# A change to a kernel

A Trainium2 kernel in raw Bass. Each change is traced through the code before it is run; then its result is given, and at the end why.

## The inputs

From the reference program:

~~~python
kernel_name = 'mk_conv_seq_d2_conv_nhwc256_r4_bc0e19'
~~~

The reference program's inputs, by name, type and shape:

~~~text
x: float32 [16, 56, 56, 64]
L0_conv_gamma: float32 [64]
L0_conv_beta: float32 [64]
L1_conv_n1_g: float32 [64]
L1_conv_n1_b: float32 [64]
L1_conv_n2_g: float32 [64]
L1_conv_n2_b: float32 [64]
L1_conv_w1: float32 [2, 8, 8, 8]
L1_conv_b1: float32 [2, 8, 8]
L1_conv_w2: float32 [2, 8, 8, 8]
L1_conv_b2: float32 [2, 8, 8]
L1_conv_mw1: float32 [64, 256]
L1_conv_mb1: float32 [256]
L1_conv_mw2: float32 [256, 64]
L1_conv_mb2: float32 [64]
~~~

## The kernel

This version passes the check below. Parts that the changes do not touch are left out, as marked.

~~~python
from contextlib import ExitStack
import numpy as np
import concourse.bass as bass
from concourse import mybir
F32 = mybir.dt.float32
ALU = mybir.AluOpType
ACT = mybir.ActivationFunctionType
AX_X = mybir.AxisListType.X
B, H, W, C = 16, 56, 56, 64
N_TOK = B * H * W
NB = 8
BS = C // NB
HID = 4 * C
KF = H // 2 + 1
PAIRS = B // 2
ROWS = 2 * H
FREE = W * C
WP = W // 2
CH = C // 2
KR = 2 * KF
KHP = (KF + 1) // 2
SPEC = KF * KF
EPS_COV, EPS_LN, LAM = 1e-3, 1e-5, 0.01
QH = HID // 4
SLICES = 7
SW = W // SLICES
S1, S2, L1, L2, INVW, TR, FIN, B_CHUNKS = 0, 8, 16, 24, 32, 40, 56, 64
A_CHUNKS, C_CHUNKS = 14, 42
RING_A, RING_B, RING_C = 2, 4, 2
B_ACT, B_DVE = 40, 24
C_ACT = 35
def b_reader(k):
    if k < L2:
        return "act", k + 1
    if k < INVW:
        return "dve", k - L2 + 1
    if k < TR:
        return "act", 24 + k - INVW + 1
    if k < FIN:
        j = k - TR
        return ("act", 32 + j // 2 + 1) if j % 2 == 0 else ("dve", 8 + j // 2 + 1)
    return "dve", 16 + k - FIN + 1
def c_reader(k):
    if k == 0:
        return "act", 1
    s, j = (k - 1) // 6, (k - 1) % 6
    if s == SLICES - 1:
        return ("act", 1 + 5 * s + j + 1) if j < 4 else ("dve", SLICES)
    return ("act", 1 + 5 * s + j + 1) if j < 5 else ("dve", s + 1)
CONST_COLS = {"f1": 2 * KR, "f2": 4 * KF, "invw": 2 * 224, "invh": ROWS, "mask1": 128, "mask2": 128,
              "halves": 128, "below": C, "ident": 128, "pilot": 128}
PARAM_COLS = {"w1": 256, "w2": 256, "mw1": 4 * 128, "mw2": 4 * 128, "beta": C, "g1": C, "b1": C, "mb2": C,
              "fb2": 256, "gamma": 1, "g2": 1, "b2": 1, "fb1": 2, "mb1": 4}
def offsets(cols):
    at, out = 0, {}
    for name, n in cols.items():
        out[name] = (at, at + n)
        at += n
    return out, at
def build(nc, x, consts, params, out):
    c_at, c_n = offsets(CONST_COLS)
    p_at, p_n = offsets(PARAM_COLS)
    x_v = x.rearrange("(t b) h w c -> t (b h) (w c)", b=2)
    out_v = out.rearrange("(t b) h w c -> t (b h) (w c)", b=2)
    with ExitStack() as ctx:
        def sb(name, shape):
            return ctx.enter_context(nc.sbuf_tensor(name, shape, F32))
        def sem(name):
            return ctx.enter_context(nc.semaphore(name))
        cst = sb("cst", [128, c_n])
        prm = sb("prm", [128, p_n])
        def cc(name, rows=128):
            return cst[0:rows, c_at[name][0]:c_at[name][1]]
        def pp(name, rows=128):
            return prm[0:rows, p_at[name][0]:p_at[name][1]]
        ident = cc("ident")
        wy = sb("wy", [128, 128])
        w1s = sb("w1s", [128, 256])
        w2s = sb("w2s", [128, 256])
        mw1m = sb("mw1m", [128, 512])
        mw1s = sb("mw1s", [128, 512])
        mw2s = sb("mw2s", [128, 512])
        lo = sb("lo", [128, 256])
        hi = sb("hi", [128, 256])
        hbias = sb("hbias", [128, 4])
        negm = sb("negm", [128, 1])
        nhalf = sb("nhalf", [128, W])
        CW = 130
        xin = sb("xin", [ROWS, FREE])
        ybuf = sb("ybuf", [ROWS, FREE])
        hbuf = sb("hbuf", [ROWS, WP * CW])
        rbuf = sb("rbuf", [ROWS, WP * CW])
        fbuf = sb("fbuf", [ROWS, FREE])
        n2 = sb("n2", [ROWS, FREE])
        xT = sb("xT", [128, WP * ROWS])
        u_r = sb("u_r", [128, CH * 2 * KR])
        p_y = sb("p_y", [128, KHP * 256])
        o_g = sb("o_g", [128, FREE])
        n2T = sb("n2T", [128, 4 * ROWS])
        hid = sb("hid", [128, 4, 4 * ROWS])
        oslice = sb("oslice", [ROWS, 2, SW * C])
        clip = sb("clip", [128, 2, 512])
        stats = sb("stats", [ROWS, W, 6])
        small = sb("small", [ROWS, 8, W])
        psum = ctx.enter_context(nc.psum_tensor("psum", [128, 8, 512], F32))
        s_cst, s_prm, s_x0, s_x1 = sem("s_cst"), sem("s_prm"), sem("s_x0"), sem("s_x1")
        s_ones, s_pilot, s_pilot_sb = sem("s_ones"), sem("s_pilot"), sem("s_pilot_sb")
        s_cent, s_gram = sem("s_cent"), sem("s_gram")
        s_dve, s_pe, s_pool = sem("s_dve"), sem("s_pe"), sem("s_pool")
        gram = psum[:, 0, 0:CW]
        pil = psum[:, 1, 0:C]
        row_ps = psum[0:1, 2, 0:C]
        outer_ps = psum[0:C, 3, 0:C]
        mcol_ps = psum[:, 4, 0:1]
        rowk_ps = [psum[0:C, 5 + j, 0:C + 1] for j in range(2)]
        wt_ps = psum[0:C, 7, 0:C]
        hb_ps = psum[:, 4, 8:12]
        pilot = sb("pilot", [128, C])
        gtmp = sb("gtmp", [C, C + 2])
        elim = sb("elim", [C, 2 * C])
        mult = sb("mult", [C, 4])
        rowd = sb("rowd", [1, 4 * C])
        scol = sb("scol", [C, 4])
        ediag = sb("ediag", [C, C])
        DV_COV = 10
        DV_DIAG = DV_COV + 3 * (C - 1) + 2
        DV_W = DV_DIAG + 2
        with nc.Block() as block:
# ... lines 129 to 131 left out
            @block.sync
            def _(sp):
                sp.dma_start(xin[:], x_v[0]).then_inc(s_x0, 16)
                sp.dma_start(cst[:], consts).then_inc(s_cst, 16)
                sp.dma_start(ybuf[:], x_v[1]).then_inc(s_x1, 16)
                sp.dma_start(prm[:], params).then_inc(s_prm, 16)
                with sp.Fori(1, PAIRS // 2) as i:
                    for j in range(2):
                        sp.wait_ge(s_cent, 2 * i - 1 + j)
                        sp.dma_start(xbuf[j][:], x_v[bass.ds(2 * i + j, 1)].rearrange("o p f -> (o p) f")).then_inc(s_x[j], 16)
            @block.gpsimd
            def _(pool):
                for t in cent:
                    nc.gpsimd.memset(t[:].rearrange("p (w k) -> p w k", k=CW)[:, :, 2 * C:CW], 1.0).then_inc(s_ones, 1)
                nc.gpsimd.memset(nhalf[:], -0.5).then_inc(s_ones, 1)
                nc.gpsimd.memset(wy[:], 0.0).then_inc(s_ones, 1)
                nc.gpsimd.memset(o_g[:], 0.0).then_inc(s_ones, 1)
                nc.gpsimd.memset(u_r[:, KR * W:], 0.0).then_inc(s_ones, 1)
                pool.wait_ge(s_dve, DV_DIAG)
                pool.wait_ge(s_ones, 6)
                nc.gpsimd.tensor_tensor(scol[:, 2:3], scol[:, 1:2], nhalf[0:C, 0:1], ALU.pow).then_inc(s_pool, 1)
            @block.vector
            def _(dve):
                count = [0]
                def link(ins, wait=True):
                    ins.then_inc(s_dve, 1)
                    count[0] += 1
                    if wait:
                        dve.wait_ge(s_dve, count[0])
                dve.wait_ge(s_pilot, 1)
                nc.vector.tensor_copy(pilot[:], pil).then_inc(s_pilot_sb, 1)
                dve.wait_ge(s_pilot_sb, 1)
                dve.wait_ge(s_ones, 2)
                def centre(j, x_count, cent_count):
                    dve.wait_ge(s_x[j], x_count)
                    if cent_count is not None:
                        dve.wait_ge(s_gram, cent_count)
                    nc.vector.tensor_tensor(
                        cent[j][:].rearrange("p (w k) -> p w k", k=CW)[:, :, 0:2 * C].rearrange("p w (t c) -> p w t c", t=2),
                        xbuf[j][:].rearrange("p (w t c) -> p w t c", t=2, c=C),
                        pilot[0:ROWS, :].unsqueeze(1).unsqueeze(1).broadcast_to((ROWS, WP, 2, C)),
                        ALU.subtract).then_inc(s_cent, 1)
                for j in range(2):
                    centre(j, 16, None)
                with dve.Fori(1, PAIRS // 2) as i:
                    for j in range(2):
                        centre(j, 16 * i + 16, 2 * i - 1 + j)
                dve.wait_ge(s_gram, PAIRS)
                link(nc.vector.tensor_copy(gtmp[:], gram[C:2 * C, C:CW]))
                link(nc.vector.tensor_tensor(gtmp[:, 0:C], gram[0:C, 0:C], gtmp[:, 0:C], ALU.add))
# ... lines 182 to 207 left out
                dve.wait_ge(s_pool, 1)
                dve.wait_ge(s_prm, 16)
                link(nc.vector.tensor_tensor(scol[:, 3:4], scol[:, 2:3], pp("gamma", C), ALU.mult))
                link(nc.vector.tensor_scalar(ediag[:], elim[:, C:2 * C], scol[:, 3:4], None, ALU.mult))
                dve.wait_ge(s_pe, 3 + C - 1 + 1)
                link(nc.vector.tensor_copy(wy[0:C, 0:C], wt_ps))
                link(nc.vector.tensor_copy(wy[C:2 * C, C:2 * C], wt_ps))
                link(nc.vector.tensor_copy(negm[:], mcol_ps))
                for t, src, mask in ((w1s, "w1", "mask1"), (w2s, "w2", "mask2")):
                    for h in range(2):
                        link(nc.vector.tensor_tensor(t[:, 128 * h:128 * h + 128],
                                                     pp(src)[:, 128 * h:128 * h + 128], cc(mask), ALU.mult))
                for t, src in ((mw1m, "mw1"), (mw2s, "mw2")):
                    for q in range(4):
                        link(nc.vector.tensor_tensor(t[:, 128 * q:128 * q + 128],
                                                     pp(src)[:, 128 * q:128 * q + 128], cc("halves"), ALU.mult))
                link(nc.vector.tensor_scalar(mw1s[:], mw1m[:], pp("g2"), None, ALU.mult))
                link(nc.vector.tensor_scalar(lo[:], pp("fb2"), -1.0, -LAM, ALU.mult, ALU.add))
                link(nc.vector.tensor_scalar(hi[:], pp("fb2"), -1.0, LAM, ALU.mult, ALU.add))
                dve.wait_ge(s_pe, 3 + C - 1 + 2)
                link(nc.vector.tensor_tensor(hbias[:], hb_ps, pp("mb1"), ALU.add))
            @block.tensor
            def _(pe):
                pe.wait_ge(s_cst, 16)
                pe.wait_ge(s_x0, 16)
                nc.tensor.matmul(pil, cc("pilot", ROWS), xin[:, 0:C], start=True, stop=True).then_inc(s_pilot, 1)
                def gram_tile(j, count, first):
                    pe.wait_ge(s_cent, count)
                    for w in range(WP):
                        last = nc.tensor.matmul(gram, cent[j][:, w * CW:w * CW + 2 * C], cent[j][:, w * CW:w * CW + CW],
                                                start=(first and w == 0), stop=False, skip_group_check=True)
                    last.then_inc(s_gram, 1)
                gram_tile(0, 1, True)
                gram_tile(1, 2, False)
                with pe.Fori(1, PAIRS // 2) as i:
                    for j in range(2):
                        gram_tile(j, 2 * i + 1 + j, False)
                pe.wait_ge(s_dve, 3)
                nc.tensor.matmul(row_ps, gtmp[:, C:C + 1], ident[0:C, 0:C], start=True, stop=True).then_inc(s_pe, 1)
                pe.wait_ge(s_dve, 4)
                nc.tensor.matmul(outer_ps, rowd[:, 0:C], rowd[:, 0:C], start=True, stop=True).then_inc(s_pe, 1)
                pe.wait_ge(s_dve, 6)
                nc.tensor.matmul(mcol_ps, rowd[:, 2 * C:4 * C], ident[0:1, 0:1], start=True, stop=True).then_inc(s_pe, 1)
                for k in range(C - 1):
                    pe.wait_ge(s_dve, DV_COV + 3 * k)
                    nc.tensor.matmul(rowk_ps[k % 2], ident[0:C, k:k + 1].broadcast_to((C, C)), elim[:, k:k + C + 1],
                                     start=True, stop=True).then_inc(s_pe, 1)
                pe.wait_ge(s_dve, DV_W)
                nc.tensor.transpose(wt_ps, ediag[:], ident[0:C, 0:C]).then_inc(s_pe, 1)
                pe.wait_ge(s_dve, DV_W + 3 + 4 + 4)
                for q in range(4):
                    last = nc.tensor.matmul(hb_ps[:, q:q + 1], mw1m[:, 128 * q:128 * q + 128], pp("b2"),
                                            start=True, stop=True)
                last.then_inc(s_pe, 1)
        x_in, pe_a, pe_b, pe_c = sem("x_in"), sem("pe_a"), sem("pe_b"), sem("pe_c")
        a_act, a_dve = sem("a_act"), sem("a_dve")
        b_act, b_dve = sem("b_act"), sem("b_dve")
        c_act, c_dve = sem("c_act"), sem("c_dve")
        var_ready = [sem("var1_ready"), sem("var2_ready")]
        rstd_ready = [sem("rstd1_ready"), sem("rstd2_ready")]
        ln_step = [sem("ln1_step"), sem("ln2_step")]
        norm_step = [sem("norm1_step"), sem("norm2_step")]
        shrink_step = sem("shrink_step")
        n1_ready, h_step, h_ready, r_ready = sem("n1_ready"), sem("h_step"), sem("h_ready"), sem("r_ready")
        n2_ready, f_biased = sem("n2_ready"), sem("f_biased")
        stored = [sem("stored0"), sem("stored1")]
        ring_a = [psum[:, j, :] for j in range(RING_A)]
        ring_b = [psum[:, RING_A + j, :] for j in range(RING_B)]
        ring_c = [psum[:, RING_A + RING_B + j, :] for j in range(RING_C)]
        u_v = u_r[0:ROWS, :].rearrange("p (m j) -> p m j", j=CH)
        r_v = u_r[:, 0:KF * 112]
# ... lines 279 to 284 left out
        def bc(ap2, n):
            return ap2.unsqueeze(2).broadcast_to((ROWS, n, C))
        def row(name, n):
            return pp(name, ROWS).unsqueeze(1).broadcast_to((ROWS, n, C))
        def turn_copy(copy, k):
            w0, n = TURN_W[k]
            t = ring_b[k % RING_B][0:KR, 0:n * 128].rearrange("p (w b c) -> p b w c", b=2, c=C)
            g = o_g[:].rearrange("p (w c) -> p w c", c=C)
            for b in range(2):
                last = copy(g[C * b:C * b + KR, w0:w0 + n, :], t[:, b])
            return last
        with nc.Block() as block:
            @block.sync
            def _(sp):
                def load(p):
                    src = x_v[p] if isinstance(p, int) else x_v[bass.ds(p, 1)].rearrange("o p f -> (o p) f")
                    sp.dma_start(xin[:], src).then_inc(x_in, 16)
                def store(p, s):
                    sp.wait_ge(c_dve, p * SLICES + s + 1)
                    o = out_v[p] if isinstance(p, int) else out_v[bass.ds(p, 1)].rearrange("o p f -> (o p) f")
                    sp.dma_start(o[:, s * SW * C:(s + 1) * SW * C], oslice[:, s % 2, :]).then_inc(stored[s % 2], 16)
                load(0)
                sp.wait_ge(pe_a, 7)
                load(1)
                sp.wait_ge(pe_a, A_CHUNKS + 7)
                load(2)
                with sp.Fori(1, PAIRS - 2) as i:
                    sp.wait_ge(pe_a, (i + 1) * A_CHUNKS + 7)
                    load(i + 2)
                    for s in range(SLICES):
                        store(i - 1, s)
                for p in range(PAIRS - 3, PAIRS):
                    for s in range(SLICES):
                        store(p, s)
                sp.wait_ge(stored[0], 16 * 4 * PAIRS)
                sp.wait_ge(stored[1], 16 * 3 * PAIRS)
            @block.tensor
            def _(pe):
# ... lines 323 to 336 left out
                def free_c(i, k):
                    j = k - RING_C
                    if j < 0:
                        if isinstance(i, int) and i == 0:
                            return ring_c[k % RING_C]
                        who, n = c_reader(j + C_CHUNKS)
                        i = i - 1
                    else:
                        who, n = c_reader(j)
                    if who == "act":
                        pe.wait_ge(c_act, i * C_ACT + n)
                    else:
                        pe.wait_ge(c_dve, i * SLICES + n)
                    return ring_c[k % RING_C]
                def transpose_x(i):
                    pe.wait_ge(x_in, 16 * i + 16)
                    for k in range(7):
                        if k >= RING_A:
                            pe.wait_ge(a_act, i * 7 + k - RING_A + 1)
                        elif not isinstance(i, int) or i > 0:
                            pe.wait_ge(a_dve, i * 7 - RING_A + k + 1)
                        t = ring_a[k % RING_A]
                        for j in range(4):
                            w = 4 * k + j
                            last = nc.tensor.transpose(t[:, j * ROWS:(j + 1) * ROWS], xin[:, w * 128:w * 128 + 128],
                                                       ident[0:ROWS, 0:ROWS])
                        last.then_inc(pe_a, 1)
# ... lines 364 to 374 left out
                def dft_h(i):
                    pe.wait_ge(h_ready, i + 1)
                    for k in range(8):
                        t = free_b(i, S1 + k)
                        for j in range(4):
                            last = nc.tensor.matmul(t[0:ROWS, j * 2 * KR:(j + 1) * 2 * KR], h_w[:, :, 4 * k + j],
                                                    cc("f1", ROWS), start=True, stop=True)
                        last.then_inc(pe_b, 1)
                def dft_w(i):
                    pe.wait_ge(b_act, i * B_ACT + S1 + 8)
                    for k in range(8):
                        t = free_b(i, S2 + k)
                        for j in range(min(4, KF - 4 * k)):
                            last = nc.tensor.matmul(t[:, j * 4 * KF:(j + 1) * 4 * KF], u_r[0:ROWS, (4 * k + j) * 128:(4 * k + j + 1) * 128],
                                                    cc("f2", ROWS), start=True, stop=True)
                        last.then_inc(pe_b, 1)
                def layer_1(i):
                    pe.wait_ge(b_act, i * B_ACT + S2 + 8)
                    for k in range(8):
                        half, b, part = k // 4, k // 2 % 2, k % 2
                        t = free_b(i, L1 + k)
                        a, z = L1_PARTS[part]
                        nc.tensor.matmul(t[:, 0:(z - a) * KF], w1s[:, 128 * half:128 * half + 128],
                                         p_v[:, b, half, a:z, :].rearrange("p k w -> p (k w)"),
                                         start=True, stop=True).then_inc(pe_b, 1)
                def layer_2(i, half):
                    pe.wait_ge(b_act, i * B_ACT + L1 + 4 * half + 4)
# ... lines 402 to 423 left out
                def turn(i, ks):
                    pe.wait_ge(b_act, i * B_ACT + 32)
                    for k in ks:
                        t = free_b(i, TR + k)
                        w0, n = TURN_W[k]
                        for j in range(n):
                            w = w0 + j
                            last = nc.tensor.transpose(t[0:TURN_M, j * 128:j * 128 + 128],
                                                       u_r[:, w:w + W * (TURN_M - 1) + 1:W], ident)
                        last.then_inc(pe_b, 1)
                def inv_h(i):
                    for k in range(8):
                        pe.wait_ge(b_act, i * B_ACT + 32 + k + 1)
                        pe.wait_ge(b_dve, i * B_DVE + 8 + k + 1)
                        t = free_b(i, FIN + k)
                        nc.tensor.matmul(t[0:ROWS, 0:7 * C], cc("invh", GR), o_g[0:GR, k * 7 * C:(k + 1) * 7 * C],
                                         start=True, stop=True).then_inc(pe_b, 1)
                def transpose_n(i, s):
                    k = 0 if s == 0 else 5 + 6 * (s - 1)
                    if s == 0:
                        pe.wait_ge(n2_ready, 2 * i + 1)
                    if s == 3:
                        pe.wait_ge(n2_ready, 2 * i + 2)
                    t = free_c(i, k)
                    for j in range(4):
                        w = 4 * s + j
                        last = nc.tensor.transpose(t[:, j * ROWS:(j + 1) * ROWS], n2[:, w * 128:w * 128 + 128],
                                                   ident[0:ROWS, 0:ROWS])
                    last.then_inc(pe_c, 1)
                def mlp(i, s):
                    pe.wait_ge(c_act, i * C_ACT + (1 if s == 0 else 5 * s + 1))
                    for q in range(4):
                        t = free_c(i, 1 + 6 * s + q)
                        nc.tensor.matmul(t[:, 0:4 * ROWS], mw1s[:, 128 * q:128 * q + 128], n2T[:],
                                         start=True, stop=True).then_inc(pe_c, 1)
                    if s < SLICES - 1:
                        transpose_n(i, s + 1)
                    k = 6 + 6 * s if s < SLICES - 1 else C_CHUNKS - 1
                    t = free_c(i, k)
                    pe.wait_ge(c_act, i * C_ACT + 1 + 5 * s + 4)
                    for j in range(4):
                        for q in range(4):
                            last = nc.tensor.matmul(t[0:ROWS, j * 128:j * 128 + 128], hid[:, q, j * ROWS:(j + 1) * ROWS],
                                                    mw2s[:, 128 * q:128 * q + 128], start=(q == 0), stop=(q == 3))
                    last.then_inc(pe_c, 1)
                def step(i, ahead, behind):
                    dft_h(i)
                    if ahead:
                        transpose_x(i + 1)
                    dft_w(i)
                    layer_1(i)
                    if ahead:
                        whiten(i + 1)
                    if behind:
                        transpose_n(i - 1, 0)
                        mlp(i - 1, 0)
                    layer_2(i, 0)
                    if behind:
                        mlp(i - 1, 1)
                    layer_2(i, 1)
                    if behind:
                        mlp(i - 1, 2)
                    inv_w(i, range(0, 4))
                    if behind:
                        mlp(i - 1, 3)
                    inv_w(i, range(4, 8))
                    if behind:
                        mlp(i - 1, 4)
                    turn(i, range(0, 8))
                    if behind:
                        mlp(i - 1, 5)
                    turn(i, range(8, 16))
                    if behind:
                        mlp(i - 1, 6)
                    inv_h(i)
# ... lines 499 to 508 left out
            def _(act):
                def ev_x(i):
                    for k in range(7):
                        act.wait_ge(pe_a, i * A_CHUNKS + k + 1)
                        nc.scalar.activation(xT[:, k * 4 * ROWS:(k + 1) * 4 * ROWS], ring_a[k % RING_A][:, 0:4 * ROWS],
                                             ACT.Identity, bias=negm[:]).then_inc(a_act, 1)
                def ev_dft_h(i):
                    for k in range(8):
                        act.wait_ge(pe_b, i * B_CHUNKS + S1 + k + 1)
                        nc.scalar.copy(u_v[:, :, 4 * k:4 * k + 4],
                                       ring_b[k % RING_B][0:ROWS, 0:8 * KR].rearrange("p (j m) -> p m j", j=4)
                                       ).then_inc(b_act, 1)
                def ev_dft_w(i):
                    for k in range(8):
                        act.wait_ge(pe_b, i * B_CHUNKS + S2 + k + 1)
                        n = min(4, KF - 4 * k)
                        t = ring_b[k % RING_B][:, 0:n * 4 * KF].rearrange("p (k s h w) -> p s h k w", s=2, h=2, w=KF)
# ... lines 526 to 530 left out
                def ev_layer_1(i):
                    for k in range(8):
                        half, b, part = k // 4, k // 2 % 2, k % 2
                        act.wait_ge(pe_b, i * B_CHUNKS + L1 + k + 1)
                        a, z = L1_PARTS[part]
                        t = ring_b[k % RING_B][:, 0:(z - a) * KF]
# ... lines 537 to 542 left out
                def ev_inv_w(i, ks):
                    for k in ks:
                        act.wait_ge(pe_b, i * B_CHUNKS + INVW + k + 1)
                        n = min(4, KF - 4 * k) * 112
                        nc.scalar.copy(r_v[:, k * 448:k * 448 + n], ring_b[k % RING_B][:, 0:n]).then_inc(b_act, 1)
                def ev_turn(i, ks):
                    for k in ks:
                        act.wait_ge(pe_b, i * B_CHUNKS + TR + k + 1)
                        turn_copy(nc.scalar.copy, k).then_inc(b_act, 1)
                def ev_n2(i, s):
                    k = 0 if s == 0 else 5 + 6 * (s - 1)
                    act.wait_ge(pe_c, i * C_CHUNKS + k + 1)
                    nc.scalar.copy(n2T[:], ring_c[k % RING_C][:, 0:4 * ROWS]).then_inc(c_act, 1)
                def gelu(i, s):
                    for q in range(4):
                        k = 1 + 6 * s + q
                        act.wait_ge(pe_c, i * C_CHUNKS + k + 1)
                        nc.scalar.activation(hid[:, q, :], ring_c[k % RING_C][:, 0:4 * ROWS], ACT.Gelu,
                                             bias=hbias[:, q:q + 1]).then_inc(c_act, 1)
                    if s < SLICES - 1:
                        ev_n2(i, s + 1)
                def step(i, ahead, behind):
                    ev_dft_h(i)
                    if ahead:
                        ev_x(i + 1)
                    ev_dft_w(i)
                    ev_layer_1(i)
                    if behind:
                        ev_n2(i - 1, 0)
                        gelu(i - 1, 0)
                        gelu(i - 1, 1)
                        gelu(i - 1, 2)
                    ev_inv_w(i, range(0, 4))
                    if behind:
                        gelu(i - 1, 3)
                    ev_inv_w(i, range(4, 8))
                    if behind:
                        gelu(i - 1, 4)
                    ev_turn(i, range(0, 8, 2))
                    if behind:
                        gelu(i - 1, 5)
                    ev_turn(i, range(8, 16, 2))
                    if behind:
                        gelu(i - 1, 6)
# ... lines 587 to 595 left out
            def _(dve):
                def moments(src, i, ln):
                    at, count = 4 * ln, [0]
                    def link(ins):
                        ins.then_inc(ln_step[ln], 1)
                        count[0] += 1
                        dve.wait_ge(ln_step[ln], i * 7 + count[0])
# ... lines 603 to 610 left out
                    link(nc.vector.scalar_tensor_tensor(var, var, 1.0 / C, dev, ALU.mult, ALU.add))
                    nc.vector.tensor_scalar(var, var, EPS_LN, None, ALU.add).then_inc(var_ready[ln], 1)
                    link(nc.vector.tensor_tensor(mean, me, mo, ALU.add))
                    link(nc.vector.tensor_scalar(mean, mean, 0.5, None, ALU.mult))
                def normalise(src, dst, i, ln, k):
                    w0, n = k * WP, WP
                    mean, rstd = small[:, 4 * ln, w0:w0 + n], small[:, 4 * ln + 3, w0:w0 + n]
                    s = src[:, w0 * C:(w0 + n) * C].rearrange("p (w c) -> p w c", c=C)
                    d = dst[:, w0 * C:(w0 + n) * C].rearrange("p (w c) -> p w c", c=C)
                    nc.vector.tensor_tensor(d, s, bc(mean, n), ALU.subtract).then_inc(norm_step[ln], 1)
                    dve.wait_ge(norm_step[ln], i * 2 + k + 1)
                    return nc.vector.tensor_tensor(d, d, bc(rstd, n), ALU.mult)
                def ln1_norm(i):
                    dve.wait_ge(rstd_ready[0], i + 1)
                    normalise(ybuf, h_nat, i, 0, 0)
                    normalise(ybuf, h_nat, i, 0, 1).then_inc(n1_ready, 1)
                def ln2(i):
                    moments(fbuf, i, 1)
                    dve.wait_ge(rstd_ready[1], i + 1)
                    for k in range(2):
                        normalise(fbuf, n2, i, 1, k).then_inc(n2_ready, 1)
                def ev_whiten(i):
                    if not isinstance(i, int) or i > 0:
                        dve.wait_ge(r_ready, i)
                    for k in range(7):
                        dve.wait_ge(pe_a, i * A_CHUNKS + 7 + k + 1)
                        nc.vector.tensor_tensor(
                            ybuf[:, k * 512:(k + 1) * 512].rearrange("p (w c) -> p w c", c=C),
                            ring_a[(k + 7) % RING_A][0:ROWS, :].rearrange("p (w c) -> p w c", c=C),
                            row("beta", 8), ALU.add).then_inc(a_dve, 1)
                def shrink(i, half):
                    for k in range(4):
                        c = 4 * half + k
                        dve.wait_ge(pe_b, i * B_CHUNKS + L2 + c + 1)
                        if c >= 2:
                            dve.wait_ge(b_dve, i * B_DVE + c - 1)
                        t = ring_b[c % RING_B]
                        parts = [(2 * KR, 0, 4)] if k < 3 else [(2 * KR, 0, 2), (KR, 2, 3)]
                        for p, (rows, a, z) in enumerate(parts):
                            n = z - a
                            v = t[0:rows, a * 128:z * 128]
                            q = clip[0:rows, k % 2, a * 128:z * 128]
                            lohi = [m[0:rows, 128 * half:128 * half + 128].unsqueeze(1).broadcast_to((rows, n, 128))
                                    for m in (lo, hi)]
                            v3, q3 = (m.rearrange("p (k m) -> p k m", m=128) for m in (v, q))
                            at = 2 * (c + (1 if half == 1 else 0) + p)
                            nc.vector.tensor_tensor(q3, v3, lohi[0], ALU.max).then_inc(shrink_step, 1)
                            dve.wait_ge(shrink_step, i * 20 + at + 1)
                            nc.vector.tensor_tensor(q3, q3, lohi[1], ALU.min).then_inc(shrink_step, 1)
                            dve.wait_ge(shrink_step, i * 20 + at + 2)
                            for r in range(2):
                                yk = y_v[0:rows, 4 * k + a:4 * k + z, 128 * r:128 * r + 128].rearrange(
                                    "p k (b h j) -> p h k b j", b=2, h=2)[:, half]
                                last = nc.vector.tensor_tensor(
                                    yk, v3.rearrange("p k (r b j) -> p r k b j", r=2, b=2)[:, r],
                                    q3.rearrange("p k (r b j) -> p r k b j", r=2, b=2)[:, r], ALU.subtract)
                        last.then_inc(b_dve, 1)
                def ev_mlp(i, s):
                    k = 6 + 6 * s if s < SLICES - 1 else C_CHUNKS - 1
                    dve.wait_ge(pe_c, i * C_CHUNKS + k + 1)
                    if s == 0:
                        dve.wait_ge(f_biased, i + 1)
                    uses = 4 if s % 2 == 0 else 3
                    if s >= 2 or not isinstance(i, int) or i > 0:
                        dve.wait_ge(stored[s % 2], 16 * (i * uses + s // 2))
                    nc.vector.tensor_tensor(oslice[:, s % 2, :], ring_c[k % RING_C][0:ROWS, :],
                                            fbuf[:, s * SW * C:(s + 1) * SW * C], ALU.add).then_inc(c_dve, 1)
                def ev_turn(i, ks):
                    for k in ks:
                        dve.wait_ge(pe_b, i * B_CHUNKS + TR + k + 1)
                        turn_copy(nc.vector.tensor_copy, k).then_inc(b_dve, 1)
                def ev_inv_h(i):
                    dve.wait_ge(r_ready, i + 1)
                    if not isinstance(i, int) or i > 0:
                        dve.wait_ge(c_dve, i * SLICES)
                    for k in range(8):
                        dve.wait_ge(pe_b, i * B_CHUNKS + FIN + k + 1)
                        nc.vector.tensor_tensor(fbuf[:, k * 7 * C:(k + 1) * 7 * C], ring_b[k % RING_B][0:ROWS, 0:7 * C],
                                                r_nat[:, k * 7 * C:(k + 1) * 7 * C], ALU.add).then_inc(b_dve, 1)
                def step(i, ahead, behind):
                    if behind:
                        dve.wait_ge(b_dve, i * B_DVE)
                        ln2(i - 1)
                    if ahead:
                        ev_whiten(i + 1)
                    if behind:
                        ev_mlp(i - 1, 0)
                    shrink(i, 0)
                    if behind:
                        ev_mlp(i - 1, 1)
                    shrink(i, 1)
                    if behind:
                        ev_mlp(i - 1, 2)
                    if ahead:
                        dve.wait_ge(a_dve, (i + 2) * 7)
                        moments(ybuf, i + 1, 0)
                    if behind:
                        ev_mlp(i - 1, 3)
                    if ahead:
                        ln1_norm(i + 1)
                    if behind:
                        ev_mlp(i - 1, 4)
                    ev_turn(i, range(1, 8, 2))
                    if behind:
                        ev_mlp(i - 1, 5)
                    ev_turn(i, range(9, 16, 2))
                    if behind:
                        ev_mlp(i - 1, 6)
                    ev_inv_h(i)
# ... lines 720 to 723 left out
                step(0, True, False)
                with dve.Fori(1, PAIRS - 1) as i:
                    step(i, True, True)
                step(PAIRS - 1, False, True)
                dve.wait_ge(b_dve, PAIRS * B_DVE)
                ln2(PAIRS - 1)
                for s in range(SLICES):
                    ev_mlp(PAIRS - 1, s)
            @block.gpsimd
            def _(pool):
                def rstd(i, ln):
                    pool.wait_ge(var_ready[ln], i + 1)
                    nc.gpsimd.tensor_tensor(small[:, 4 * ln + 3, :], small[:, 4 * ln + 2, :], nhalf[0:ROWS, :],
                                            ALU.pow).then_inc(rstd_ready[ln], 1)
                h3, y3, r3, f3 = (t.rearrange("p (w c) -> p w c", c=C) for t in (h_nat, ybuf[:], r_nat, fbuf[:]))
                def scale_h(i):
                    pool.wait_ge(n1_ready, i + 1)
                    nc.gpsimd.tensor_tensor(h3, h3, row("g1", W), ALU.mult).then_inc(h_step, 1)
                    pool.wait_ge(h_step, i + 1)
                    nc.gpsimd.tensor_tensor(h3, h3, row("b1", W), ALU.add).then_inc(h_ready, 1)
                def residual(i):
                    if not isinstance(i, int) or i > 0:
                        pool.wait_ge(b_dve, i * B_DVE)
                    pool.wait_ge(h_ready, i + 1)
                    nc.gpsimd.tensor_tensor(r3, h3, y3, ALU.add).then_inc(r_ready, 1)
                def bias_f(i):
                    pool.wait_ge(n2_ready, 2 * i + 2)
                    nc.gpsimd.tensor_tensor(f3, f3, row("mb2", W), ALU.add).then_inc(f_biased, 1)
                rstd(0, 0)
                scale_h(0)
# ... lines 754 to 767 left out
GR = C + KR
TURN_M = 65
L1_PARTS = [(0, 15), (15, KF)]
TURN_W = [(7 * (k // 2) + (0 if k % 2 == 0 else 4), 4 if k % 2 == 0 else 3) for k in range(16)]
def constants():
    at, n = offsets(CONST_COLS)
    c = np.zeros((128, n), np.float32)
    def put(name, m):
        c[:m.shape[0], at[name][0]:at[name][1]] = m.reshape(m.shape[0], -1)
    pos, k = np.arange(H), np.arange(KF)
# ... lines 778 to 812 left out
    m2 = np.zeros((2, 2, CH, 2, 2, CH))
    for b in range(2):
        for r in range(2):
            m2[b, r, :, 0, b] = same * (1.0 if r == 0 else -1.0)
            m2[b, r, :, 1, b] = same
    put("mask2", m2.reshape(128, -1))
    put("halves", np.kron(np.eye(2), np.ones((64, 64))))
    put("below", -np.tril(np.ones((C, C)), -1))
    put("ident", np.eye(128))
    put("pilot", np.full((ROWS, 128), 1.0 / ROWS))
    return c
def layout(i):
    at, n = offsets(PARAM_COLS)
    p = np.zeros((128, n), np.float32)
    def put(name, m):
        p[:m.shape[0], at[name][0]:at[name][1]] = m.reshape(m.shape[0], -1)
    def rows(v):
        return np.broadcast_to(v.reshape(1, -1), (128, v.size))
    G = CH // BS
    w1 = i["L1_conv_w1"].reshape(2, 2, G, BS, BS)
    w2 = i["L1_conv_w2"].reshape(2, 2, G, BS, BS)
# ... lines 834 to 840 left out
    a = np.zeros((2, 2, G, BS, 2, 2, 2, G, BS), np.float32)
    for r in range(2):
        for ro in range(2):
            part = ro if r == 0 else 1 - ro
            a[:, r, :, :, :, ro] = w2[part].transpose(1, 2, 0, 3)[None, :, :, :, None, None, :]
    put("w2", a.reshape(128, -1))
    m = i["L1_conv_mw1"].reshape(1, C, 4, 1, QH)
    put("mw1", np.broadcast_to(m, (2, C, 4, 2, QH)).reshape(128, -1))
    m = i["L1_conv_mw2"].reshape(4, QH, C).transpose(1, 0, 2)[None, :, :, None, :]
    put("mw2", np.broadcast_to(m, (2, QH, 4, 2, C)).reshape(128, -1))
    put("beta", rows(i["L0_conv_beta"]))
    put("g1", rows(i["L1_conv_n1_g"]))
    put("b1", rows(i["L1_conv_n1_b"]))
    put("mb2", rows(i["L1_conv_mb2"]))
    fb2 = i["L1_conv_b2"].reshape(2, 2, CH).transpose(1, 0, 2)
    put("fb2", rows(np.broadcast_to(fb2[:, :, None, :], (2, 2, 2, CH))))
    put("gamma", i["L0_conv_gamma"].reshape(C, 1))
    put("g2", np.tile(i["L1_conv_n2_g"], 2).reshape(128, 1))
    put("b2", np.tile(i["L1_conv_n2_b"], 2).reshape(128, 1))
    fb1 = i["L1_conv_b1"].reshape(2, 2, CH).transpose(0, 2, 1)
    put("fb1", np.broadcast_to(fb1[None], (2, 2, CH, 2)).reshape(128, 2))
    mb1 = i["L1_conv_mb1"].reshape(4, QH).T
    put("mb1", np.broadcast_to(mb1[None], (2, QH, 4)).reshape(128, 4))
    return p
def kernel(**inputs):
    import numpy as _np
    import concourse.bacc as _bacc
    from concourse.bass_utils import run_bass_kernel_spmd as _run
    i = {k: _np.asarray(v) for k, v in inputs.items()}
    arrays = {"x_dram": _np.ascontiguousarray(i["x"]), "consts_dram": constants(), "params_dram": layout(i)}
    nc = _bacc.Bacc("TRN2", target_bir_lowering=False, num_devices=1)
    aps = {k: nc.dram_tensor(k, v.shape, F32, kind="ExternalInput").ap() for k, v in arrays.items()}
    out = nc.dram_tensor("out_dram", (B, H, W, C), F32, kind="ExternalOutput").ap()
    build(nc, aps["x_dram"], aps["consts_dram"], aps["params_dram"], out)
    r = _run(nc, [arrays], core_ids=[0])
    return r.results[0]["out_dram"]
~~~

## The check

Each version is built for the chip and then run in the instruction-level simulator with its race detector on. The run must end, and the outputs must be finite and agree with the reference within bounds. A version can fail by a data race, a semaphore race, a deadlock, NaN or inf, wrong values, a read of memory that it has not written, or a refusal by the build. The simulator fills memory that was never written with NaN and refuses most reads of bytes that still belong to an earlier tile. The race detector takes semaphore waits and drains, with what follows from them, as order. Queue order serves between TensorE's matmuls and transposes, except in the row-tile case below; on another engine it does not order a compute instruction's write after an earlier compute instruction's read, whatever the distance. It also counts as data races, when nothing orders them, two engines on one PSUM bank and 32-partition quadrant, reads included; two matmuls from different row tiles of one tiling mode into one bank and quadrant; and two Pool instructions in which different Q7 cores both read or both write the same 16 partitions, the cores being counted from each operand's start partition. A wait on an engine's compute instruction covers its earlier compute instructions. Most reads of SBUF or PSUM bytes last written under another tensor's name are refused, padding included.

## Change 1, to the kernel above

~~~diff
--- before.py
+++ after.py
@@ -3,6 +3,7 @@
 import concourse.bass as bass
 from concourse import mybir
 F32 = mybir.dt.float32
+F32R = mybir.dt.float32r
 ALU = mybir.AluOpType
 ACT = mybir.ActivationFunctionType
 AX_X = mybir.AxisListType.X
@@ -21,14 +22,14 @@
 KHP = (KF + 1) // 2
 SPEC = KF * KF
 EPS_COV, EPS_LN, LAM = 1e-3, 1e-5, 0.01
-QH = HID // 4
+HH = HID // 2
 SLICES = 7
 SW = W // SLICES
 S1, S2, L1, L2, INVW, TR, FIN, B_CHUNKS = 0, 8, 16, 24, 32, 40, 56, 64
 A_CHUNKS, C_CHUNKS = 14, 42
 RING_A, RING_B, RING_C = 2, 4, 2
 B_ACT, B_DVE = 40, 24
-C_ACT = 35
+C_ACT, C_DVE = 28, 14
 def b_reader(k):
     if k < L2:
         return "act", k + 1
@@ -40,17 +41,23 @@
         j = k - TR
         return ("act", 32 + j // 2 + 1) if j % 2 == 0 else ("dve", 8 + j // 2 + 1)
     return "dve", 16 + k - FIN + 1
+def lo_done(s):
+    return 1 if s == 0 else 2 * s
+def out_done(s):
+    return C_DVE if s == SLICES - 1 else 2 * s + 3
 def c_reader(k):
     if k == 0:
-        return "act", 1
+        return "dve", lo_done(0)
     s, j = (k - 1) // 6, (k - 1) % 6
-    if s == SLICES - 1:
-        return ("act", 1 + 5 * s + j + 1) if j < 4 else ("dve", SLICES)
-    return ("act", 1 + 5 * s + j + 1) if j < 5 else ("dve", s + 1)
+    if j < 4:
+        return "act", 4 * s + j + 1
+    if j == 4 and s < SLICES - 1:
+        return "dve", lo_done(s + 1)
+    return "dve", out_done(s)
 CONST_COLS = {"f1": 2 * KR, "f2": 4 * KF, "invw": 2 * 224, "invh": ROWS, "mask1": 128, "mask2": 128,
-              "halves": 128, "below": C, "ident": 128, "pilot": 128}
-PARAM_COLS = {"w1": 256, "w2": 256, "mw1": 4 * 128, "mw2": 4 * 128, "beta": C, "g1": C, "b1": C, "mb2": C,
-              "fb2": 256, "gamma": 1, "g2": 1, "b2": 1, "fb1": 2, "mb1": 4}
+              "below": C, "ident": 128, "pilot": 128}
+PARAM_COLS = {"w1": 256, "w2": 256, "mw1": HID, "mw2": 2 * 128, "beta": C, "g1": C, "b1": C, "mb2": C,
+              "fb2": 256, "gamma": 1, "g2": 1, "b2": 1, "fb1": 2, "mb1": 2}
 def offsets(cols):
     at, out = 0, {}
     for name, n in cols.items():
@@ -63,8 +70,8 @@
     x_v = x.rearrange("(t b) h w c -> t (b h) (w c)", b=2)
     out_v = out.rearrange("(t b) h w c -> t (b h) (w c)", b=2)
     with ExitStack() as ctx:
-        def sb(name, shape):
-            return ctx.enter_context(nc.sbuf_tensor(name, shape, F32))
+        def sb(name, shape, dtype=F32):
+            return ctx.enter_context(nc.sbuf_tensor(name, shape, dtype))
         def sem(name):
             return ctx.enter_context(nc.semaphore(name))
         cst = sb("cst", [128, c_n])
@@ -77,12 +84,12 @@
         wy = sb("wy", [128, 128])
         w1s = sb("w1s", [128, 256])
         w2s = sb("w2s", [128, 256])
-        mw1m = sb("mw1m", [128, 512])
-        mw1s = sb("mw1s", [128, 512])
-        mw2s = sb("mw2s", [128, 512])
+        mw1s = sb("mw1s", [128, HID])
+        mw1h = sb("mw1h", [128, HID], F32R)
+        mw1l = sb("mw1l", [128, HID], F32R)
         lo = sb("lo", [128, 256])
         hi = sb("hi", [128, 256])
-        hbias = sb("hbias", [128, 4])
+        hbias = sb("hbias", [128, 2])
         negm = sb("negm", [128, 1])
         nhalf = sb("nhalf", [128, W])
         CW = 130
@@ -96,8 +103,8 @@
         u_r = sb("u_r", [128, CH * 2 * KR])
         p_y = sb("p_y", [128, KHP * 256])
         o_g = sb("o_g", [128, FREE])
-        n2T = sb("n2T", [128, 4 * ROWS])
-        hid = sb("hid", [128, 4, 4 * ROWS])
+        n2T = sb("n2T", [128, 2, 4 * ROWS], F32R)
+        hid = sb("hid", [HH, 2, 2, 4 * ROWS])
         oslice = sb("oslice", [ROWS, 2, SW * C])
         clip = sb("clip", [128, 2, 512])
         stats = sb("stats", [ROWS, W, 6])
@@ -114,7 +121,7 @@
         mcol_ps = psum[:, 4, 0:1]
         rowk_ps = [psum[0:C, 5 + j, 0:C + 1] for j in range(2)]
         wt_ps = psum[0:C, 7, 0:C]
-        hb_ps = psum[:, 4, 8:12]
+        hb_ps = psum[:, 4, 8:10]
         pilot = sb("pilot", [128, C])
         gtmp = sb("gtmp", [C, C + 2])
         elim = sb("elim", [C, 2 * C])
@@ -217,11 +224,9 @@
                     for h in range(2):
                         link(nc.vector.tensor_tensor(t[:, 128 * h:128 * h + 128],
                                                      pp(src)[:, 128 * h:128 * h + 128], cc(mask), ALU.mult))
-                for t, src in ((mw1m, "mw1"), (mw2s, "mw2")):
-                    for q in range(4):
-                        link(nc.vector.tensor_tensor(t[:, 128 * q:128 * q + 128],
-                                                     pp(src)[:, 128 * q:128 * q + 128], cc("halves"), ALU.mult))
-                link(nc.vector.tensor_scalar(mw1s[:], mw1m[:], pp("g2"), None, ALU.mult))
+                link(nc.vector.tensor_scalar(mw1s[:], pp("mw1"), pp("g2"), None, ALU.mult))
+                link(nc.vector.tensor_copy(mw1h[:], mw1s[:]))
+                link(nc.vector.tensor_tensor(mw1l[:], mw1s[:], mw1h[:].bitcast(F32), ALU.subtract))
                 link(nc.vector.tensor_scalar(lo[:], pp("fb2"), -1.0, -LAM, ALU.mult, ALU.add))
                 link(nc.vector.tensor_scalar(hi[:], pp("fb2"), -1.0, LAM, ALU.mult, ALU.add))
                 dve.wait_ge(s_pe, 3 + C - 1 + 2)
@@ -254,9 +259,9 @@
                                      start=True, stop=True).then_inc(s_pe, 1)
                 pe.wait_ge(s_dve, DV_W)
                 nc.tensor.transpose(wt_ps, ediag[:], ident[0:C, 0:C]).then_inc(s_pe, 1)
-                pe.wait_ge(s_dve, DV_W + 3 + 4 + 4)
-                for q in range(4):
-                    last = nc.tensor.matmul(hb_ps[:, q:q + 1], mw1m[:, 128 * q:128 * q + 128], pp("b2"),
+                pe.wait_ge(s_prm, 16)
+                for m in range(2):
+                    last = nc.tensor.matmul(hb_ps[:, m:m + 1], pp("mw1", C)[:, HH * m:HH * m + HH], pp("b2", C),
                                             start=True, stop=True)
                 last.then_inc(s_pe, 1)
         x_in, pe_a, pe_b, pe_c = sem("x_in"), sem("pe_a"), sem("pe_b"), sem("pe_c")
@@ -269,7 +274,7 @@
         norm_step = [sem("norm1_step"), sem("norm2_step")]
         shrink_step = sem("shrink_step")
         n1_ready, h_step, h_ready, r_ready = sem("n1_ready"), sem("h_step"), sem("h_ready"), sem("r_ready")
-        n2_ready, f_biased = sem("n2_ready"), sem("f_biased")
+        n2_ready, f_biased, hi_ready = sem("n2_ready"), sem("f_biased"), sem("hi_ready")
         stored = [sem("stored0"), sem("stored1")]
         ring_a = [psum[:, j, :] for j in range(RING_A)]
         ring_b = [psum[:, RING_A + j, :] for j in range(RING_B)]
@@ -300,7 +305,7 @@
                     src = x_v[p] if isinstance(p, int) else x_v[bass.ds(p, 1)].rearrange("o p f -> (o p) f")
                     sp.dma_start(xin[:], src).then_inc(x_in, 16)
                 def store(p, s):
-                    sp.wait_ge(c_dve, p * SLICES + s + 1)
+                    sp.wait_ge(c_dve, p * C_DVE + out_done(s))
                     o = out_v[p] if isinstance(p, int) else out_v[bass.ds(p, 1)].rearrange("o p f -> (o p) f")
                     sp.dma_start(o[:, s * SW * C:(s + 1) * SW * C], oslice[:, s % 2, :]).then_inc(stored[s % 2], 16)
                 load(0)
@@ -346,7 +351,7 @@
                     if who == "act":
                         pe.wait_ge(c_act, i * C_ACT + n)
                     else:
-                        pe.wait_ge(c_dve, i * SLICES + n)
+                        pe.wait_ge(c_dve, i * C_DVE + n)
                     return ring_c[k % RING_C]
                 def transpose_x(i):
                     pe.wait_ge(x_in, 16 * i + 16)
@@ -451,20 +456,27 @@
                                                    ident[0:ROWS, 0:ROWS])
                     last.then_inc(pe_c, 1)
                 def mlp(i, s):
-                    pe.wait_ge(c_act, i * C_ACT + (1 if s == 0 else 5 * s + 1))
+                    pe.wait_ge(c_dve, i * C_DVE + lo_done(s))
                     for q in range(4):
+                        v, m = q // 2, q % 2
                         t = free_c(i, 1 + 6 * s + q)
-                        nc.tensor.matmul(t[:, 0:4 * ROWS], mw1s[:, 128 * q:128 * q + 128], n2T[:],
-                                         start=True, stop=True).then_inc(pe_c, 1)
+                        for wt, p in ((mw1h, 0), (mw1l, 1)):
+                            last = nc.tensor.matmul(t[:, 0:4 * ROWS], wt[:, HH * m:HH * m + HH], n2T[:, v, :],
+                                                    start=(p == 0), stop=(p == 1))
+                        last.then_inc(pe_c, 1)
                     if s < SLICES - 1:
                         transpose_n(i, s + 1)
                     k = 6 + 6 * s if s < SLICES - 1 else C_CHUNKS - 1
                     t = free_c(i, k)
-                    pe.wait_ge(c_act, i * C_ACT + 1 + 5 * s + 4)
-                    for j in range(4):
-                        for q in range(4):
-                            last = nc.tensor.matmul(t[0:ROWS, j * 128:j * 128 + 128], hid[:, q, j * ROWS:(j + 1) * ROWS],
-                                                    mw2s[:, 128 * q:128 * q + 128], start=(q == 0), stop=(q == 3))
+                    pe.wait_ge(c_act, i * C_ACT + 4 * s + 4)
+                    for w in range(SW):
+                        at, zeros = (w * C, 32) if w < SW - 1 else (w * C - 32, 0)
+                        for m in range(2):
+                            last = nc.tensor.matmul(t[0:ROWS, at:at + 96],
+                                                    hid[:, m, w % 2, (w // 2) * ROWS:(w // 2 + 1) * ROWS],
+                                                    pp("mw2")[:, 128 * m + zeros:128 * m + zeros + 96],
+                                                    start=(w == 0 and m == 0), stop=(w == SW - 1 and m == 1),
+                                                    skip_group_check=True)
                     last.then_inc(pe_c, 1)
                 def step(i, ahead, behind):
                     dft_h(i)
@@ -552,13 +564,15 @@
                 def ev_n2(i, s):
                     k = 0 if s == 0 else 5 + 6 * (s - 1)
                     act.wait_ge(pe_c, i * C_CHUNKS + k + 1)
-                    nc.scalar.copy(n2T[:], ring_c[k % RING_C][:, 0:4 * ROWS]).then_inc(c_act, 1)
+                    for v in range(2):
+                        nc.scalar.copy(n2T[C * v:C * v + C, v, :],
+                                       ring_c[k % RING_C][C * v:C * v + C, 0:4 * ROWS]).then_inc(hi_ready, 1)
                 def gelu(i, s):
                     for q in range(4):
                         k = 1 + 6 * s + q
                         act.wait_ge(pe_c, i * C_CHUNKS + k + 1)
-                        nc.scalar.activation(hid[:, q, :], ring_c[k % RING_C][:, 0:4 * ROWS], ACT.Gelu,
-                                             bias=hbias[:, q:q + 1]).then_inc(c_act, 1)
+                        nc.scalar.activation(hid[:, q % 2, q // 2, :], ring_c[k % RING_C][:, 0:4 * ROWS], ACT.Gelu,
+                                             bias=hbias[:, q % 2:q % 2 + 1]).then_inc(c_act, 1)
                     if s < SLICES - 1:
                         ev_n2(i, s + 1)
                 def step(i, ahead, behind):
@@ -665,7 +679,18 @@
                                     yk, v3.rearrange("p k (r b j) -> p r k b j", r=2, b=2)[:, r],
                                     q3.rearrange("p k (r b j) -> p r k b j", r=2, b=2)[:, r], ALU.subtract)
                         last.then_inc(b_dve, 1)
+                def ev_rest(i, s):
+                    k = 0 if s == 0 else 5 + 6 * (s - 1)
+                    dve.wait_ge(pe_c, i * C_CHUNKS + k + 1)
+                    for v in range(2):
+                        dve.wait_ge(hi_ready, i * 2 * SLICES + 2 * s + v + 1)
+                        last = nc.vector.tensor_tensor(n2T[C * (1 - v):C * (1 - v) + C, v, :],
+                                                       ring_c[k % RING_C][C * v:C * v + C, 0:4 * ROWS],
+                                                       n2T[C * v:C * v + C, v, :].bitcast(F32), ALU.subtract)
+                    last.then_inc(c_dve, 1)
                 def ev_mlp(i, s):
+                    if s < SLICES - 1:
+                        ev_rest(i, s + 1)
                     k = 6 + 6 * s if s < SLICES - 1 else C_CHUNKS - 1
                     dve.wait_ge(pe_c, i * C_CHUNKS + k + 1)
                     if s == 0:
@@ -682,7 +707,7 @@
                 def ev_inv_h(i):
                     dve.wait_ge(r_ready, i + 1)
                     if not isinstance(i, int) or i > 0:
-                        dve.wait_ge(c_dve, i * SLICES)
+                        dve.wait_ge(c_dve, i * C_DVE)
                     for k in range(8):
                         dve.wait_ge(pe_b, i * B_CHUNKS + FIN + k + 1)
                         nc.vector.tensor_tensor(fbuf[:, k * 7 * C:(k + 1) * 7 * C], ring_b[k % RING_B][0:ROWS, 0:7 * C],
@@ -694,6 +719,7 @@
                     if ahead:
                         ev_whiten(i + 1)
                     if behind:
+                        ev_rest(i - 1, 0)
                         ev_mlp(i - 1, 0)
                     shrink(i, 0)
                     if behind:
@@ -727,6 +753,7 @@
                 step(PAIRS - 1, False, True)
                 dve.wait_ge(b_dve, PAIRS * B_DVE)
                 ln2(PAIRS - 1)
+                ev_rest(PAIRS - 1, 0)
                 for s in range(SLICES):
                     ev_mlp(PAIRS - 1, s)
             @block.gpsimd
@@ -816,7 +843,6 @@
             m2[b, r, :, 0, b] = same * (1.0 if r == 0 else -1.0)
             m2[b, r, :, 1, b] = same
     put("mask2", m2.reshape(128, -1))
-    put("halves", np.kron(np.eye(2), np.ones((64, 64))))
     put("below", -np.tril(np.ones((C, C)), -1))
     put("ident", np.eye(128))
     put("pilot", np.full((ROWS, 128), 1.0 / ROWS))
@@ -844,10 +870,10 @@
             part = ro if r == 0 else 1 - ro
             a[:, r, :, :, :, ro] = w2[part].transpose(1, 2, 0, 3)[None, :, :, :, None, None, :]
     put("w2", a.reshape(128, -1))
-    m = i["L1_conv_mw1"].reshape(1, C, 4, 1, QH)
-    put("mw1", np.broadcast_to(m, (2, C, 4, 2, QH)).reshape(128, -1))
-    m = i["L1_conv_mw2"].reshape(4, QH, C).transpose(1, 0, 2)[None, :, :, None, :]
-    put("mw2", np.broadcast_to(m, (2, QH, 4, 2, C)).reshape(128, -1))
+    put("mw1", np.tile(i["L1_conv_mw1"], (2, 1)))
+    m = np.zeros((HH, 2, 128), np.float32)
+    m[:, :, 32:32 + C] = i["L1_conv_mw2"].reshape(2, HH, C).transpose(1, 0, 2)
+    put("mw2", m)
     put("beta", rows(i["L0_conv_beta"]))
     put("g1", rows(i["L1_conv_n1_g"]))
     put("b1", rows(i["L1_conv_n1_b"]))
@@ -859,8 +885,7 @@
     put("b2", np.tile(i["L1_conv_n2_b"], 2).reshape(128, 1))
     fb1 = i["L1_conv_b1"].reshape(2, 2, CH).transpose(0, 2, 1)
     put("fb1", np.broadcast_to(fb1[None], (2, 2, CH, 2)).reshape(128, 2))
-    mb1 = i["L1_conv_mb1"].reshape(4, QH).T
-    put("mb1", np.broadcast_to(mb1[None], (2, QH, 4)).reshape(128, 4))
+    put("mb1", i["L1_conv_mb1"].reshape(2, HH).T)
     return p
 def kernel(**inputs):
     import numpy as _np
~~~

### Trace

1. Hunks in order.
- `F32R` added; `HH = 128` replaces `QH`; `C_ACT, C_DVE = 28, 14`.
- `lo_done`, `out_done`, new `c_reader` mapping for `ring_c` (banks 6, 7).
- "halves" dropped; "mw1" 256 columns, "mw2" 256, "mb1" 2.
- `sb` takes a dtype; `mw1s` [128,256], `mw1h`, `mw1l` F32R; `hbias` [128,2]; `n2T` [128,2,448] F32R; `hid` [128,2,2,448]; `hb_ps` = bank 4, columns 8:10.
- Block 1 DVE: scale, copy to `mw1h`, remainder to `mw1l`.
- Block 1 PE: the bias matmuls wait on `s_prm` instead of `s_dve`.
- `hi_ready` added; `store`, `free_c`, `ev_inv_h` use `C_DVE`.
- `mlp`: two F32R matmuls per q; second layer as 16 overlapping 96-column matmuls.
- `ev_n2` writes diagonal halves of `n2T`; `gelu` reindexed; `ev_rest` writes the other halves.
- `layout` for mw1, mw2, mb1.

2. The removed wait in block 1. The old line was `pe.wait_ge(s_dve, DV_W + 3 + 4 + 4)`. The new one is `pe.wait_ge(s_prm, 16)`. It covers the operands: `pp("mw1", C)` and `pp("b2", C)` lie in `prm`, which the DMA signals with `then_inc(s_prm, 16)`. The output is another matter. `hb_ps = psum[:, 4, 8:10]` and `mcol_ps = psum[:, 4, 0:1]` share bank 4 on all 128 partitions, so on all four quadrants. Does any DVE read of bank 4 still come after PE's last wait on `s_dve`?

3. Counting `s_dve`. `DV_COV = 10`, `DV_DIAG = 10 + 189 + 2 = 201`, `DV_W = 203`. After Pool's `pow`, which waits on `DV_DIAG`, DVE links `scol[:, 3:4]` (202) and `ediag` (203), matching `DV_W`. Then `dve.wait_ge(s_pe, 3 + C - 1 + 1)` = 67, the transpose. The next links are the `wy` copy (204), the second `wy` copy (205) and `tensor_copy(negm[:], mcol_ps)` (206). The old wait for 214 covered 206.

4. The new schedule. PE's last `s_dve` wait is `pe.wait_ge(s_dve, DV_W)` = 203, before the transpose. `s_prm` already stands at 16 then, since DVE passed `dve.wait_ge(s_prm, 16)` before link 202. PE therefore issues both `hb_ps` matmuls straight after the transpose, and increments `s_pe` to 68.
- PE write after DVE read: PE has seen only `s_dve` ≥ 203; the read is link 206. No order.
- DVE read after PE write: DVE has waited for `s_pe` ≥ 67 only. The wait for `3 + C - 1 + 2` = 68 comes later, just before the `hbias` add. No order.
- No indirect path exists: `s_prm` comes from a DMA issued at kernel start, and Pool's increment precedes link 202.

The columns are disjoint (0 against 8:10). The Trainium skill's page "PSUM — Partial Sum Buffer" states that two engines on one bank and quadrant collide even on disjoint columns, and the check counts that pair as a race. The lines 182 to 207 are left out, but they precede link 202 and cannot order link 206 against a later matmul. In time the matmuls would likely finish before link 206, but no semaphore says so. This is a bank conflict in bank 4 between the `hb_ps` matmuls and the `negm` copy.

5. Operand legality, met earlier at build. F32R tiles are written by DVE `tensor_copy` and `tensor_tensor` and by ACT `copy`, and read back through `.bitcast(F32)`. Both matmul operands in `mlp` layer 1 are F32R, stationary [128,128], moving [128,448], output 448 ≤ 512 columns. Which engines may write float32r the Trainium skill does not say. `ev_rest` has one PSUM input and one SBUF input, both starting at partition `C*v`, with the output shifted by 64; the passing `wy[C:2*C, ...]` copy also shifts, and only one SBUF input exists, so the two-SBUF-input rule does not bite. A refusal cannot be shown from the printed lines, nor fully excluded.

6. `c_dve` sequence per pair: `ev_rest(0)` =1, then `ev_mlp(0)`: `ev_rest(1)` =2, output 0 =3; `ev_mlp(1)`: 4, 5; `ev_mlp(5)`: `ev_rest(6)` =12, output =13; `ev_mlp(6)`: output =14. `lo_done(1)=2`, `lo_done(6)=12`, `out_done(0)=3`, `out_done(5)=13`, `out_done(6)=14`. All agree. `c_act`: four per slice, 28; `c_reader` gives `4*s + j + 1`. `hi_ready`: two per slice, 14 per pair; the wait `i*14 + 2*s + v + 1` matches.

7. Slots of `ring_c`. Chunk k=7 (s=1, q=0) frees on k=5, the transpose for slice 1: `c_reader(5)` = `lo_done(1)`, whose DVE instruction followed both `hi_ready` waits, so ACT's reads are covered too. k=8 frees on k=6: `out_done(0)`. For the next pair k=0 frees on 40 (s=6, j=3: act 28) and k=1 on 41 (s=6, j=4: `out_done(6)`). These close.

8. ACT and DVE on the transpose bank. ACT reads partitions 0:64 then 64:128. DVE's v=0 waits `hi_ready` for ACT's v=0 and reads partitions 0:64, while ACT's v=1 reads 64:128: other quadrants. DVE's v=1 waits for ACT's v=1. In SBUF, DVE v=0 writes `n2T[64:128, 0]` and ACT v=1 writes `n2T[64:128, 1]`, disjoint. Rewriting `n2T` for slice s+1 waits on `pe_c` for the transpose, issued after the four q groups that read it, and those followed `lo_done(s)`, which covers DVE's earlier read. All four quarters of `n2T` are written before `mlp` passes `lo_done(s)`.

9. Deadlock test. PE `mlp(i-1,0)` needs `ev_rest(i-1,0)`, which needs ACT's `ev_n2(i-1,0)` after `ev_layer_1(i)`; DVE reaches it after `ev_whiten(i+1)`, and PE issues `whiten` and `transpose_n` before `mlp`. `mlp(s)` needs `ev_rest(s)` from `ev_mlp(s-1)`, which DVE runs before the `shrink` that follows. The second layer's slot k=6 frees on k=4 (act). No cycle among the printed lines; `layer_2`, `inv_w` and `free_b` are partly left out.

10. Second layer values. "mw2" block m holds zeros 0:32, weights 32:96, zeros 96:128. For w<7, `zeros=32` takes weights then 32 zeros, output `64w : 64w+96`; w=7 takes zeros then weights at 416:512. Only the first matmul starts, clearing the bank's bits; w=1 adds onto the zeros at 64:96 and overwrites 96:160. w=7 adds zero on 416:448, adds on 448:480, overwrites 480:512. All 512 columns get written. Layer 1 forms (hi+lo)·(Wh+Wl), with `g2` and mw1 tiled over both halves. `hid[:, m, w%2, (w//2)*ROWS]` matches `gelu`'s `hid[:, q%2, q//2]`. The arithmetic is consistent.

11. Weighing. The main loop's counts, slots and values close. A build refusal over F32R operands is possible but unsupported by any printed rule. The unordered pair in bank 4, `hb_ps` matmuls against `tensor_copy(negm[:], mcol_ps)`, exists on every schedule and lies in block 1, before any other new code of the loop runs. The forecast is a data race, as a PSUM bank conflict.

Verdict before the run: it fails with a data race (chance of passing: 7 in 100).

### Result

The version failed with a data race.

~~~text
PsumBankConflict: PSUM bank conflict (core 0): DVE READ(psum) and the earlier PE WRITE(psum) both use PSUM bank 4, partitions 0-31, and nothing orders them: the earlier instruction is PE instruction #294 and engine DVE is only synchronized with PE instructions through #292.
Prior Instruction I-895 :  PE Matmult out=[dt.float32@psum_set+2057:[[4096, 128], [1, 1]]] in=[dt.float32@prm_set+1538:[[1543, 64], [1, 1]], dt.float32@prm_set+640:[[1543, 64], [1, 128]]] start_tensor_calc=True stop_tensor_calc=True tile_size=(64, 128) tile_position=(0, 0)  update:S[s_pe]++1
Current Instruction I-602 : DVE TensorCopy wait:S[s_dve]>=205 out=[dt.float32@negm_set:[[1, 128], [1, 1]]] in=[dt.float32@psum_set+2048:[[4096, 128], [1, 1]]]  update:S[s_dve]++1
~~~

## Trying a fix

Trace step 4 found this fault: PE instruction #294, I-895, is the second `hb_ps` matmul, and DVE's I-602 is the `negm` copy, link 206, both in bank 4. The repair makes PE wait for `s_dve` at `DV_W + 3` before these matmuls.

~~~diff
--- before.py
+++ after.py
@@ -261,4 +261,5 @@
                 nc.tensor.transpose(wt_ps, ediag[:], ident[0:C, 0:C]).then_inc(s_pe, 1)
                 pe.wait_ge(s_prm, 16)
+                pe.wait_ge(s_dve, DV_W + 3)
                 for m in range(2):
                     last = nc.tensor.matmul(hb_ps[:, m:m + 1], pp("mw1", C)[:, HH * m:HH * m + HH], pp("b2", C),
~~~

`DV_W + 3` is 206, the count of the `negm` copy, so its read precedes both matmuls; the `hbias` add already waits for 68 on `s_pe`. Links 204 to 206 need only 67, from the transpose issued earlier, so no cycle arises. The remaining risk is a fault in the main loop that this one hid: the float32r halves, the split `n2T` writes or the overlapping second-layer matmuls. Their printed counts and slots close. Chance of passing: 85 in 100.

The patched version passed the check.

The run confirms that the wait for 206 orders the `negm` copy before both bias matmuls and that no second fault follows in the simulator; the patched version was not run on a chip. The patch cures the fault and keeps the whole change. It gives up only the overlap of these matmuls with links 204 to 206. Moving `hb_ps` to bank 1, whose one DVE read in the printed lines of block 1 comes before link 1, might also serve; lines 182 to 207 are left out, and that is not run.

## Why change 1 failed

Nothing ordered the `hb_ps` matmuls against the `negm` copy, and both use bank 4. The check counts two engines on one PSUM bank and 32-partition quadrant, with no order between them, as a race, and the Trainium skill, "PSUM — Partial Sum Buffer", says that they collide even on disjoint columns. The passing kernel held these matmuls until `s_dve` reached 214, a count that covered the copy. That page says an overlap on a chip raises `PSUM_COLLISION` and that colliding readers mostly get wrong data.

The trace in hindsight. The forecast was right. Steps 2 to 4 decided it.

Step 3 took 202 and 203 from the constants across left-out lines; step 4's remark on timing was a guess, and step 9 rested partly on left-out lines. The patched version adds one wait and nothing else, so its pass settles step 5 (the build accepts the F32R operands) and, for the simulator alone, bears out the conclusions of steps 6 to 10. The trace named no second fault, and none appeared.

To carry over. When a wait before a matmul is removed or replaced because its operands now come from elsewhere, check what the old count also covered on the output side: every other engine's access to the same PSUM bank and quadrant, disjoint columns included.
